# A change to a kernel

A Trainium2 kernel in raw Bass. Each change is traced through the code before it is run; then its result is given, and at the end why.

## The inputs

From the reference program:

~~~python
kernel_name = 'mk_adaln_d2_jaxref_r8_912b45'
~~~

The reference program's inputs, by name, type and shape:

~~~text
L0_attn_x: float32 [2, 2048, 128]
L0_attn_Wq: float32 [128, 128]
L0_attn_Wk: float32 [128, 128]
L0_attn_Wv: float32 [128, 128]
L0_ffn_w_gate: float32 [352, 128]
L0_ffn_w_up: float32 [352, 128]
L0_ffn_w_down: float32 [128, 352]
L0_c: float32 [2, 128]
L0_wmod: float32 [128, 768]
L1_attn_qk: float32 [128, 128]
L1_attn_ov: float32 [128, 128]
L1_ffn_gate_w: float32 [8, 128]
L1_ffn_lb_bias: float32 [8]
L1_ffn_expert_gate_w: float32 [8, 64, 128]
L1_ffn_expert_up_w: float32 [8, 64, 128]
L1_ffn_expert_down_w: float32 [8, 128, 64]
L1_ffn_shared_gate_w: float32 [128, 128]
L1_ffn_shared_up_w: float32 [128, 128]
L1_ffn_shared_down_w: float32 [128, 128]
L1_c: float32 [2, 128]
L1_wmod: float32 [128, 768]
~~~

## The kernel

This version passes the check below. Parts that the changes do not touch are left out, as marked.

~~~python
from contextlib import ExitStack
import concourse.bass as bass
import numpy as np
from concourse import mybir
P = 128
BATCH, SEQ, D = 2, 2048, 128
TILES = SEQ // P
GROUP = 4
GROUPS = TILES // GROUP
BANK = 512
INNER = 352
BLOCK = 16
EXPERTS, EI, SI = 8, 64, 128
PAIRS = EXPERTS // 2
UNITS = PAIRS + 1
K_TILES = -(-INNER // P)
# ... lines 17 to 19 left out
ROUND = 1.5 * 2.0 ** 22
# ... lines 21 to 25 left out
AX = mybir.AxisListType
# ... lines 27 to 38 left out
    tiles = [(j, P) for j in range(i + 1)]
# ... lines 40 to 43 left out
    total, out = 0, {}
# ... lines 45 to 51 left out
SLOTS = 2 * TILES
FP4_PARTS = ((0, 1), (1, GROUP))
FFN_LAG, DOWN_LAG = 6, 8
# ... lines 55 to 90 left out
TURN_AT = {key: n + 1 for n, key in enumerate([(b, *key) for b in range(BATCH) for key in turn_order(b)])}
ALL_TURNS = len(TURN_AT)
# ... lines 93 to 102 left out
def build(nc, x, cos, sin, wq, wk, wv, w_gate, w_up, w_down, c0, wmod0, qk, ov, gate_w, lb_bias,
          e_gate, e_up, e_down, s_gate, s_up, s_down, c1, wmod1, out):
    ctx = ExitStack()
    with ctx:
        def sb(name, shape, dt=F32):
            return ctx.enter_context(nc.sbuf_tensor(name, shape, dt))
        def sem(name):
            return ctx.enter_context(nc.semaphore(name))
        x_sb = sb("x_sb", [P, BATCH * TILES, P])
        rope_cos = sb("rope_cos", [P, SEQ])
        rope_sin = sb("rope_sin", [P, SEQ])
        RAW = ["c", "wq", "wk", "wv", "gate_w"]
        raw = sb("raw", [P, len(RAW), P])
        RAW_AT = {name: n for n, name in enumerate(RAW)}
        moe_raw = sb("moe_raw", [P, 3 * UNITS, P])
        EDGE_TILE = EDGE_FROM // GROUP * GROUP
# ... lines 119 to 137 left out
        COLUMNS = ((0, 0), (0, 1), (1, 0), (1, 1), (1, 3), (1, 4), (1, 5), (0, 2), (0, 5))
        GB1, GA0, GB0 = 6, 7, 8
        mod_col = sb("mod_col", [P, BATCH, len(COLUMNS)])
        ident = sb("ident", [P, P])
        ident_b = sb("ident_b", [P, P], BF16)
        ones = sb("ones", [P, P])
        mask0 = sb("mask0", [P, P + 2], BF16)
        mask1 = sb("mask1", [P, P], BF16)
        unpick = sb("unpick", [P, PAIRS, P], BF16)
        half = sb("half", [P, 2, GROUP])
        priority = sb("priority", [P, EXPERTS])
        bn = sb("bn", [P, 3, GROUP, 6])
        mv = sb("mv", [P, 3, GROUP, 2])
        veps = sb("veps", [P, 3, GROUP])
        rstd = sb("rstd", [P, 3, GROUP])
        minus_mean = sb("minus_mean", [P, 2, GROUP])
# ... lines 154 to 160 stand in the diff
        hT = sb("hT", [P, SEQ])
        hT_all = sb("hT_all", [P, BATCH * SEQ])
        fp4_raw, fp4_abs = hT_all[:, 0:FP4_W], hT_all[:, FP4_W:2 * FP4_W]
        q_parts, k_parts, h_parts = ([sb(f"{n}_high", [P, SEQ], F32R), sb(f"{n}_low", [P, SEQ], F32R)]
                                     for n in ("q", "k", "h"))
        rope_t = sb("rope_t", [P, 4, BANK])
        v_sb = sb("v_sb", [P, TILES, V_W])
# ... lines 168 to 184 left out
        hT_group = sb("hT_group", [P, GROUP * P])
        silu_g = sb("silu_g", [P, 2, INNER])
        hq = sb("hq", [P, 2, INNER])
        hqT = sb("hqT", [P, K_TILES * P])
# ... lines 189 to 210 stand in the diff
        TURN, OUT_AT, GATE, UP = 4, 5, 6, 7
        DOWN = slice(2 * P, 3 * P)
        SUMS = bank(7, 3 * P, 3 * P + 2 * EXPERTS)
# ... lines 214 to 223 left out
        moe_w_loaded = sem("moe_w_loaded")
# ... lines 225 to 234 left out
        xn_ready = sem("xn_ready")
# ... lines 236 to 250 left out
        copied = sem("copied")
# ... lines 252 to 254 left out
        shift_ready = sem("shift_ready")
# ... lines 256 to 270 left out
        logits_ready = sem("logits_ready")
        logits_sum = sem("logits_sum")
        sigm_ready = sem("sigm_ready")
# ... lines 274 to 286 stand in the diff
        moe_product = sem("moe_product")
        moe_h_high = sem("moe_h_high")
        moe_in_high = sem("moe_in_high")
        moe_in_ready = sem("moe_in_ready")
        moe_down = sem("moe_down")
        moe_y_ready = sem("moe_y_ready")
        moe_turned = sem("moe_turned")
        out_ready = sem("out_ready")
# ... lines 295 to 366 left out
        def _(pool):
# ... lines 368 to 415 left out
            for b in range(BATCH):
# ... lines 417 to 471 left out
                for s in range(SLOTS):
# ... lines 473 to 490 left out
                    if s % GROUP == GROUP - 1:
                        scale_and_shift(1 + (at(NORM2_SLOT) is not None), b * 2 * GROUPS + s // GROUP + 1)
                    if at(NORM2_SLOT + 2) is not None:
# ... lines 494 to 501 stand in the diff
            pe.wait_ge(c_loaded, 64)
            pe.transpose(bank(TURN, 0, 2 * BATCH), raw[0:2 * BATCH, RAW_AT["c"], :],
                         ident[0:2 * BATCH, 0:2 * BATCH]).then_inc(setup_pe, 1)
            pe.wait_ge(setup_act, 1)
            for n, (l, chunk) in enumerate(COLUMNS):
                mm = pe.matmul(bank(3, 2 * n, 2 * n + 2), wmod_sb[:, l, chunk * P:(chunk + 1) * P],
                               silu_c[:, 2 * l:2 * l + 2], start=True, stop=True)
            mm.then_inc(setup_pe, 1)
# ... lines 510 to 520 left out
            def keep_clock(free_bank, times):
                for _ in range(times):
                    pe.matmul(bank(free_bank), ident_b[:], unpick[:].rearrange("p q n -> p (q n)"), start=True, stop=True)
# ... lines 524 to 551 left out
            def score_products(s, c):
# ... lines 553 to 574 left out
                mm.then_inc(scores_ready, 1)
            def project_v_of(batch, g, weights):
                for t in range(GROUP):
                    mm = pe.matmul(bank(UP, t * P, (t + 1) * P), hT[:, (g * GROUP + t) * P:(g * GROUP + t + 1) * P],
                                   weights[:, bass.ds(batch, 1), :].rearrange("p a n -> p (a n)"),
                                   start=True, stop=True)
                mm.then_inc(v_proj_ready, 1)
            def first_values_and_scores(b, batch):
                pe.wait_ge(roped, (b + 1) * 4 * GROUPS + 4)
# ... lines 584 to 589 stand in the diff
                def bank_free(key):
                    pe.wait_ge(copied, TURN_AT[b, *key])
                def out_of_bank(key):
                    pe.wait_ge(copied, TURN_AT[b, *key] + 1)
                def turn_group(key):
                    kind, g = key
                    if kind in ("fp4_first", "fp4_rest"):
                        part = int(kind == "fp4_rest")
                        pe.wait_ge(xq_ready, 2 * (b * GROUPS + g) + part + 1)
                        bank_free(key)
                        for t in range(*FP4_PARTS[part]):
                            mm = pe.transpose(bank(TURN, t * P, (t + 1) * P), xq[:, t * P:(t + 1) * P], ident[:])
                        mm.then_inc(turned, 1)
                        return
                    bank_free(key)
                    keep_clock(TURN, WAITED_FOR.get(key, 0))
                    if kind in ("norm0", "next"):
                        pe.wait_ge(xn0_ready, b * GROUPS + g + 1 + (GROUPS if kind == "next" else 0))
                    else:
                        pe.wait_ge(xn_ready, b * len(XN_AT) + XN_AT[key] + 1)
                    turn_normed(g)
# ... lines 611 to 636 left out
                def scores(s, c):
                    layer, i = divmod(s, TILES)
                    done = min(c, len(score_chunks(*divmod(s - 1, TILES))) - 1)
                    pe.wait_ge(exp_done, b * SCORES + SCORES_BEFORE[divmod(s - 1, TILES)] + done + 1)
                    if i % GROUP == 0 and c == 0:
# ... lines 642 to 647 stand in the diff
                def turn_probs(s, c):
                    layer, i = divmod(s, TILES)
                    first, chunk = c * BANK, turn_chunks(layer, i)[c]
                    last = first + sum(size for _, size in chunk)
                    need = max(k for k, (at, w) in enumerate(score_chunks(layer, i)) if at < last)
# ... lines 653 to 725 left out
                def logits(g):
                    out_of_bank(("norm3", g))
                    if g == 0:
                        pe.wait_ge(gu_used, b * TILES + TILES)
                    if b + 1 < BATCH and g >= GROUPS - 2:
                        pe.wait_ge(roped, (b + 1) * 4 * GROUPS + 4)
                    if g < 3:
                        pe.wait_ge(v_ready, b * 2 * GROUPS + GROUPS + min(g + 3, GROUPS))
                    for t in range(GROUP):
                        mm = pe.matmul(bank(UP, t * EXPERTS, (t + 1) * EXPERTS), hT_group[:, t * P:(t + 1) * P],
                                       router_T[:], start=True, stop=True)
                    mm.then_inc(logits_ready, 1)
                for s in range(SLOTS):
# ... lines 739 to 746 left out
                    for c in range(max(n, following - 1)):
# ... lines 748 to 753 left out
                        if c + 1 < following:
                            scores(s + 1, c + 1)
                        if c == min(1, n - 1) and ffn_tile(s, DOWN_LAG) is not None:
                            down(s - DOWN_LAG)
                        if 1 <= c < n:
# ... lines 759 to 840 stand in the diff
            act.activation(silu_c[:], bank(TURN, 0, 2 * BATCH), ACT.Silu).then_inc(setup_act, 1)
            def turned_group(n):
                act.wait_ge(setup_pe, n + 4)
                return bank(TURN + n % GROUP)
            src = turned_group(0)
            for n, (plain, rot) in enumerate(((wqT, wqrT), (wkT, wkrT))):
                cols = src[:, n * P:(n + 1) * P]
# ... lines 848 to 864 left out
            for b in range(BATCH):
                src = turned_group(4 + b).rearrange("p (k n) -> p k n", n=P)
                act.activation(w_dg[:, b, 0:K_TILES - 1, :], src[:, 0:K_TILES - 1, :], ACT.Copy)
                act.activation(w_dg[0:K_SIZE[-1], b, K_TILES - 1, :], src[0:K_SIZE[-1], K_TILES - 1, :],
                               ACT.Copy).then_inc(setup_act, 1)
            def put_v_at(g, n):
# ... lines 871 to 873 left out
                act.activation(v_sb[:, g * GROUP:(g + 1) * GROUP, 0:P],
                               bank(UP).rearrange("p (t d) -> p t d", d=P), ACT.Copy).then_inc(v_ready, 1)
            def first_exp(b):
                start, width = score_chunks(0, 0)[0]
# ... lines 878 to 883 stand in the diff
                def filled(key):
                    act.wait_ge(turned, TURN_AT[b, *key] + 1)
                def copy_group(key):
                    kind, g = key
                    filled(key)
                    if kind in ("fp4_first", "fp4_rest"):
                        a, z = FP4_PARTS[kind == "fp4_rest"]
                        act.activation(xqT[:, a * P:z * P], bank(TURN, a * P, z * P), ACT.Copy).then_inc(copied, 1)
# ... lines 892 to 904 left out
                def normalise(kind, t, g):
                    return act.activation(xn[:, g, t * P:(t + 1) * P], x_sb[:, b * TILES + g * GROUP + t, :], ACT.Identity,
                                          scale=rstd[:, kind, t:t + 1], bias=shift[:, kind, t:t + 1])
# ... lines 908 to 978 left out
                for s in range(SLOTS):
# ... lines 980 to 1000 left out
                            normalise_1(group_at(s, NORM1_SLOT + 1))
                    if s >= FP4_SLOT:
# ... lines 1003 to 1050 stand in the diff
            def link(ins):
                steps[0] += 1
                ins.then_inc(dve_step, 1)
                dve.wait_ge(dve_step, steps[0])
# ... lines 1055 to 1137 left out
            def first_maximum(b):
                start, width = score_chunks(0, 0)[0]
                dve.wait_ge(scores_ready, (b + 1) * SCORES + 1)
# ... lines 1141 to 1146 stand in the diff
                def statistics(kind, t):
                    return dve.bn_stats(bn[:, kind, t % GROUP, :], x_tile(t))
                def normalise(kind, n, g):
                    dve.wait_ge(rstd_ready[kind // 2], b * NORM_GROUPS[kind] + n + 1)
                    for t in range(GROUP):
                        ins = dve.tensor_scalar(xn[:, g, t * P:(t + 1) * P], x_tile(g * GROUP + t), mv[:, kind, t, 0:1],
                                                rstd[:, kind, t:t + 1], ALU.subtract, ALU.mult)
                    return ins
                def normalise_in_slot(s):
                    at = lambda first: group_at(s, first + 1)
                    if early_group(s, NORM0_SLOT + 1) is not None:
                        normalise(2, early_group(s, NORM0_SLOT + 1), early_group(s, NORM0_SLOT + 1)).then_inc(xn0_ready, 1)
                    if at(NORM3_SLOT + 1) is not None:
                        dve.wait_ge(xn_ready, b * len(XN_AT) + XN_AT["norm3", at(NORM3_SLOT + 1)])
                        normalise(0, GROUPS + at(NORM3_SLOT + 1), at(NORM3_SLOT + 1)).then_inc(xn_ready, 1)
# ... lines 1162 to 1248 left out
                def add_down(n):
                    dve.wait_ge(down_ready, b * TILES + n + 1)
                    dve.tensor_tensor(x_tile(n), x_tile(n), bank(OUT_AT, DOWN.start, DOWN.stop),
                                      ALU.add).then_inc(x_ffn, 1)
                    dve.wait_ge(x_ffn, b * TILES + n + 1)
# ... lines 1254 to 1259 stand in the diff
                                      ALU.add).then_inc(logits_sum, 1)
                def q_low(g):
                    cols = slice(g * BANK, (g + 1) * BANK)
                    dve.wait_ge(q_high, b * GROUPS + g + 1)
                    dve.scalar_tensor_tensor(out=q_parts[1][:, cols], in0=bank(GATE), scalar=float(D) ** -0.5,
                                             in1=q_parts[0][:, cols].bitcast(F32), op0=ALU.mult,
                                             op1=ALU.subtract).then_inc(q_ready, 1)
                link(dve.tensor_copy(mod_row_now[:], mod_row[:, bass.ds(b, 1), :, :].rearrange("p a k n -> p (a k) n")))
                for s in range(SLOTS):
# ... lines 1269 to 1274 stand in the diff
                        rotate(early_group(s, K0_SLOT), 0, (GATE, UP))
                    if early_group(s, Q0_SLOT) is not None:
                        rotate(early_group(s, Q0_SLOT), 1, (GATE, UP))
# ... lines 1278 to 1290 left out
                            quantise_h(n)
                    if early_group(s, NORM0_SLOT) is not None:
# ... lines 1293 to 1396 stand in the diff
        "L1_ffn_shared_down_w", "L1_c", "L1_wmod"]
def rope_tables():
# ... lines 1399 to 1401 left out
    scale = np.float32(D ** -0.25)
# ... lines 1403 to 1420 left out
~~~

## The check

Each version is built for the chip and then run in the instruction-level simulator with its race detector on. The run must end, and the outputs must be finite and agree with the reference within bounds. A version can fail by a data race, a semaphore race, a deadlock, NaN or inf, wrong values, a read of memory that it has not written, or a refusal by the build. The simulator fills memory that was never written with NaN and refuses most reads of bytes that still belong to an earlier tile.

## Change 1, to the kernel above

~~~diff
--- before.py
+++ after.py
@@ -154,7 +154,6 @@
         shift = sb("shift", [P, 2, GROUP])
         tick = sb("tick", [P, 1])
         xn = sb("xn", [P, GROUPS, GROUP * P])
-        gb_now = sb("gb_now", [P, 1])
         mod_row_now = sb("mod_row_now", [P, 2, P])
         mod_next = sb("mod_next", [P, len(COLUMNS)])
         mod_now = sb("mod_now", [P, len(COLUMNS)])
@@ -189,22 +188,29 @@
         qh = sb("qh", [P, 3, INNER // BLOCK])
         logits_sb = sb("logits_sb", [P, BATCH * TILES, EXPERTS])
         ALL = BATCH * TILES
-        rt = [hT[:, n * ALL * EXPERTS:(n + 1) * ALL * EXPERTS].rearrange("p (t e) -> p t e", e=EXPERTS)
+        rt = [rope_sin[:, n * ALL * EXPERTS:(n + 1) * ALL * EXPERTS].rearrange("p (t e) -> p t e", e=EXPERTS)
               for n in range(6)]
         rc = sb("rc", [P, 8, ALL])
-        unsel = xn[:].rearrange("p g n -> p (g n)").bitcast(BF16).rearrange("p (t n) -> p t n", n=P)
-        unselT = v_sb[:].rearrange("p t n -> p (t n)")[:, 0:SEQ].bitcast(BF16)
-        totals = sb("totals", [P, 2 * EXPERTS])
-        mean_w = sb("mean_w", [P, 4, EXPERTS])
+        ROUTE_PARTS = ((0, ALL - 2 * GROUP), (ALL - 2 * GROUP, ALL))
+        unsel = sb("unsel", [P, ALL, EXPERTS], BF16)
+        unselT = rope_cos[0:EXPERTS, :].bitcast(BF16)
+        UNSEL_STEP = 8
+        totals = sb("totals", [P, len(ROUTE_PARTS), 2 * EXPERTS])
+        mean_w = sb("mean_w", [P, 2, EXPERTS])
         mean_c = sb("mean_c", [P, PAIRS])
         MOE_DEPTH = 4
+        MOE_UNITS = BATCH * GROUPS * UNITS
+        OUT_LAG = 5
         moe_s, moe_y = (probs[:, 0, n * 2 * BANK:(n + 1) * 2 * BANK].rearrange("p (k n) -> p k n", n=BANK)
                         for n in range(2))
         moe_h = probs[:, 1, :].rearrange("p (k n) -> p k n", n=BANK)
-        moe_h_parts = [t[:].rearrange("p (k n) -> p k n", n=BANK) for t in k_parts]
+        moe_h_parts = [t[:].rearrange("p (k n) -> p k n", n=BANK) for t in h_parts]
         moe_in = q_parts[0][:].rearrange("p (k part n) -> p k part n", part=2, n=BANK)
-        moe_w = [t[:, 0:3 * UNITS * P] for t in h_parts]
+        moe_w = [t[:, 0:3 * UNITS * P] for t in k_parts]
         DOWN_AT = 2 * UNITS * P
+        MOE_W_SLOT, MOE_W_PIECES = TILES + GROUP + 2, [range(a, min(a + GROUP, 3 * UNITS)) for a in range(0, 3 * UNITS, GROUP)]
+        EXP_SLOT, ROUTE_SLOT = SLOTS - 5, SLOTS - 3
+        BY_TANH = 3
         ps = ctx.enter_context(nc.psum_tensor("ps", [P, 8 * BANK], F32))
         def bank(n, a=0, b=BANK, rows=P):
             return ps[0:rows, n * BANK + a:n * BANK + b]
@@ -274,13 +280,12 @@
         unsel_ready = sem("unsel_ready")
         unsel_turned = sem("unsel_turned")
         unselT_ready = sem("unselT_ready")
-        unsel_zeroed = sem("unsel_zeroed")
         moe_w_turned = sem("moe_w_turned")
+        moe_w_high = sem("moe_w_high")
         moe_w_ready = sem("moe_w_ready")
         sums_ready = sem("sums_ready")
         mean_ready = sem("mean_ready")
         totals_ready = sem("totals_ready")
-        gb_ready = sem("gb_ready")
         moe_gu_ready = sem("moe_gu_ready")
         moe_silu = sem("moe_silu")
         moe_h_ready = sem("moe_h_ready")
@@ -494,8 +499,6 @@
                         keys_low(at(NORM2_SLOT + 2))
                     if at(FP4_SLOT) is not None:
                         xq_scaled(at(FP4_SLOT))
-            pool.wait_ge(logits_ready, BATCH * GROUPS)
-            pool.memset(unsel, 0.0).then_inc(unsel_zeroed, 1)
         @block.tensor
         def _(pe):
             pe.wait_ge(consts, 5)
@@ -584,6 +587,59 @@
                 project_v_of(batch, 0, wv_g)
                 pe.wait_ge(q_ready, (b + 1) * Q_READY + 2)
                 score_products(0, 0)
+            def turn_moe_weights(piece):
+                if piece:
+                    pe.wait_ge(moe_w_ready, piece)
+                else:
+                    pe.wait_ge(moe_w_loaded, 16 * 6)
+                for k, n in enumerate(MOE_W_PIECES[piece]):
+                    mm = pe.transpose(bank(3, k * P, (k + 1) * P), moe_raw[:, n, :], ident[:])
+                mm.then_inc(moe_w_turned, 1)
+            def turn_unsel(step, dst):
+                pe.wait_ge(unsel_ready, 1 + (step == 3))
+                if step >= 2:
+                    pe.wait_ge(unselT_ready, step)
+                for k in range(UNSEL_STEP):
+                    tile = bank(dst, k * EI, (k + 1) * EI, EXPERTS).bitcast(BF16)
+                    mm = pe.transpose(tile, unsel[:, step * UNSEL_STEP + k, :], ident_b[:])
+                mm.then_inc(unsel_turned, 1)
+            def moe_gate_up(m):
+                group, u = divmod(m, UNITS)
+                pair = 2 * (m % 2)
+                if m >= 2:
+                    pe.wait_ge(moe_product, m - 1)
+                if u == 0:
+                    pe.wait_ge(moe_in_ready, group + 1)
+                if u == 1:
+                    pe.wait_ge(unselT_ready, group // 2 + 1)
+                if m == 1:
+                    pe.wait_ge(unselT_ready, 2)
+                three_passes(bank(pair), u * P, moe_in[:, group % 2, 0, :], moe_in[:, group % 2, 1, :], True, u == 0)
+                if u:
+                    pe.matmul(bank(pair), unpick[0:EXPERTS, u - 1, :], unselT[:, group * BANK:(group + 1) * BANK],
+                              start=False, stop=True)
+                three_passes(bank(pair + 1), (UNITS + u) * P, moe_in[:, group % 2, 0, :], moe_in[:, group % 2, 1, :],
+                             True, True).then_inc(moe_gu_ready, 1)
+            def three_passes(dst, at, high, low, start, stop):
+                weights = [w[:, at:at + P] for w in moe_w]
+                pe.matmul(dst, weights[0], high, start=start, stop=False)
+                pe.matmul(dst, weights[0], low, start=False, stop=False)
+                return pe.matmul(dst, weights[1], high, start=False, stop=stop)
+            def moe_out(m):
+                group, u = divmod(m, UNITS)
+                pe.wait_ge(moe_h_ready, m + 1)
+                if u == 0 and group >= 1:
+                    pe.wait_ge(moe_y_ready, group)
+                high, low = (t[:, m % MOE_DEPTH, :] for t in moe_h_parts)
+                three_passes(bank(6), DOWN_AT + u * P, high, low, u == 0, u == UNITS - 1).then_inc(moe_down, 1)
+            def turn_y(group):
+                pe.wait_ge(moe_y_ready, group + 1)
+                if group >= 2:
+                    pe.wait_ge(out_ready, group - 1)
+                for t in range(GROUP):
+                    mm = pe.transpose(bank(TURN + group % 2, t * P, (t + 1) * P), moe_y[:, group % 2, t * P:(t + 1) * P],
+                                      ident[:])
+                mm.then_inc(moe_turned, 1)
             pe.wait_ge(setup_dve, 3)
             first_values_and_scores(-1, 0)
             for b in range(BATCH):
@@ -642,6 +698,8 @@
                         pe.wait_ge(q_ready, b * Q_READY + (2 * GROUPS + i // GROUP + 1 if layer else 2 * (i // GROUP) + 2))
                         if layer:
                             pe.wait_ge(keys_ready, b * GROUPS + i // GROUP + 1)
+                        if b + 1 == BATCH and s == SLOTS - GROUP:
+                            pe.wait_ge(moe_w_ready, len(MOE_W_PIECES))
                     if layer == 0 and i % GROUP == GROUP - 1 and i + 1 < TILES and c == 0:
                         pe.wait_ge(q_ready, b * Q_READY + 2 * (i // GROUP) + 3)
                     score_products(s, c)
@@ -759,82 +817,45 @@
                             values(s, c - 1)
                     if group_at(s, LOGIT_SLOT) is not None:
                         logits(group_at(s, LOGIT_SLOT))
+                    if b + 1 == BATCH and 0 <= s - MOE_W_SLOT < len(MOE_W_PIECES):
+                        turn_moe_weights(s - MOE_W_SLOT)
+                    if b + 1 == BATCH and s == SLOTS - 1:
+                        for step in range(2):
+                            turn_unsel(step, 2 + step)
                     values(s, n - 1)
                 pe.wait_ge(logits_sum, b * GROUPS + GROUPS - 1)
                 if b + 1 < BATCH:
                     first_values_and_scores(b, b + 1)
-                keep_clock(GATE, 11 if b + 1 < BATCH else 18)
-                turn_group(("norm3", GROUPS - 1))
-                keep_clock(GATE, 4)
-                if b + 1 < BATCH:
+                    keep_clock(GATE, 11)
+                    turn_group(("norm3", GROUPS - 1))
+                    keep_clock(GATE, 4)
                     pe.wait_ge(v_ready, (b + 1) * 2 * GROUPS + 1)
-                logits(GROUPS - 1)
-            pe.wait_ge(moe_w_loaded, 16 * 6)
-            pe.wait_ge(logits_sum, BATCH * GROUPS)
-            pe.wait_ge(copied, ALL_TURNS + 1)
-            for n in range(3 * UNITS):
-                mm = pe.transpose(bank(4 + n // GROUP, n % GROUP * P, (n % GROUP + 1) * P), moe_raw[:, n, :], ident[:])
-            mm.then_inc(moe_w_turned, 1)
-            keep_clock(3, 17)
-            pe.wait_ge(unsel_ready, 1)
-            for t in range(BATCH * TILES):
-                half_bank = bank(t // 8, (t % 8) * EI, (t % 8 + 1) * EI).bitcast(BF16)
-                mm = pe.transpose(half_bank, unsel[:, t, :], ident_b[:])
-                if t % TILES == TILES - 1:
-                    mm.then_inc(unsel_turned, 1)
-            pe.wait_ge(unselT_ready, 1)
-            keep_clock(0, 10)
-            pe.wait_ge(totals_ready, 1)
-            pe.wait_ge(moe_w_ready, 2)
-            pe.matmul(SUMS, ones[:], totals[:], start=True, stop=True).then_inc(sums_ready, 1)
-            for b in range(BATCH):
-                def moe_gate_up(n):
-                    g, u = divmod(n, UNITS)
-                    pair = 2 * (n % 2)
-                    if n >= 2:
-                        pe.wait_ge(moe_product, b * UNITS * GROUPS + n - 1)
-                    if n < BATCH:
-                        pe.wait_ge(unselT_ready, n + 1)
-                    if u == 0:
-                        pe.wait_ge(moe_in_ready, b * GROUPS + g + 1)
-                    three_passes(bank(pair), u * P, moe_in[:, g % 2, 0, :], moe_in[:, g % 2, 1, :], True, u == 0)
-                    if u:
-                        pe.matmul(bank(pair), unpick[:, u - 1, :], unselT[:, bass.ds(b * SEQ + g * BANK, BANK)],
-                                  start=False, stop=True)
-                    three_passes(bank(pair + 1), (UNITS + u) * P, moe_in[:, g % 2, 0, :], moe_in[:, g % 2, 1, :],
-                                 True, True).then_inc(moe_gu_ready, 1)
-                def three_passes(dst, at, high, low, start, stop):
-                    weights = [w[:, at:at + P] for w in moe_w]
-                    pe.matmul(dst, weights[0], high, start=start, stop=False)
-                    pe.matmul(dst, weights[0], low, start=False, stop=False)
-                    return pe.matmul(dst, weights[1], high, start=False, stop=stop)
-                def moe_out(n):
-                    g, u = divmod(n, UNITS)
-                    pe.wait_ge(moe_h_ready, b * UNITS * GROUPS + n + 1)
-                    if u == 0 and g >= 1:
-                        pe.wait_ge(moe_y_ready, b * GROUPS + g)
-                    high, low = (t[:, n % MOE_DEPTH, :] for t in moe_h_parts)
-                    three_passes(bank(6), DOWN_AT + u * P, high, low, u == 0, u == UNITS - 1).then_inc(moe_down, 1)
-                def turn_y(g):
-                    pe.wait_ge(moe_y_ready, b * GROUPS + g + 1)
-                    if g >= 2:
-                        pe.wait_ge(out_ready, b * GROUPS + g - 1)
-                    for t in range(GROUP):
-                        mm = pe.transpose(bank(TURN + g % 2, t * P, (t + 1) * P), moe_y[:, g % 2, t * P:(t + 1) * P],
-                                          ident[:])
-                    mm.then_inc(moe_turned, 1)
-                N = UNITS * GROUPS
-                LEAD = MOE_DEPTH - 1
-                for n in range(LEAD):
-                    moe_gate_up(n)
-                pe.wait_ge(mean_ready, 1)
-                for n in range(N):
-                    if n + LEAD < N:
-                        moe_gate_up(n + LEAD)
-                    moe_out(n)
-                    if n % UNITS == 1 and n >= UNITS:
-                        turn_y(n // UNITS - 1)
-                turn_y(GROUPS - 1)
+                    logits(GROUPS - 1)
+                else:
+                    moe_gate_up(0)
+                    moe_gate_up(1)
+                    turn_group(("norm3", GROUPS - 1))
+                    moe_gate_up(2)
+                    logits(GROUPS - 1)
+            for m in range(3, OUT_LAG + 2):
+                moe_gate_up(m)
+            moe_out(0)
+            pe.wait_ge(totals_ready, len(ROUTE_PARTS))
+            for part in range(len(ROUTE_PARTS)):
+                mm = pe.matmul(SUMS, ones[:], totals[:, part, :], start=(part == 0), stop=(part == len(ROUTE_PARTS) - 1))
+            mm.then_inc(sums_ready, 1)
+            moe_out(1)
+            for m in range(OUT_LAG + 2, MOE_UNITS + OUT_LAG):
+                if m < MOE_UNITS:
+                    moe_gate_up(m)
+                if m in (UNSEL_STEP, UNSEL_STEP + UNITS):
+                    pe.wait_ge(mean_ready, 1)
+                    turn_unsel(2 + (m > UNSEL_STEP), 7)
+                moe_out(m - OUT_LAG)
+                group, u = divmod(m - OUT_LAG, UNITS)
+                if u == 1 and group:
+                    turn_y(group - 1)
+            turn_y(BATCH * GROUPS - 1)
         @block.scalar
         def _(act):
             act.wait_ge(setup_pe, 1)
@@ -878,6 +899,42 @@
                 act.wait_ge(max_ready, (b + 1) * SLOTS + 1)
                 act.activation(probs[:, 0, start:start + width], ps[:, start:start + width], ACT.Exp,
                                bias=neg_max[:, 0:1]).then_inc(exp_done, 1)
+            def put_moe_weights(piece):
+                n = len(MOE_W_PIECES[piece]) * P
+                act.wait_ge(moe_w_turned, piece + 1)
+                act.activation(moe_w[0][:, piece * BANK:piece * BANK + n], bank(3, 0, n), ACT.Copy).then_inc(moe_w_high, 1)
+            def exp_logits(part):
+                a, z = ROUTE_PARTS[part]
+                act.wait_ge(logits_sum, z // GROUP)
+                act.activation(rt[0][:, a:z, :], logits_sb[:, a:z, :], ACT.Exp, scale=-1.0).then_inc(sigm_ready, 1)
+            def put_unsel(step, src):
+                cols = UNSEL_STEP * P
+                act.wait_ge(unsel_turned, step + 1)
+                act.activation(unselT[:, step * cols:(step + 1) * cols], bank(src, rows=EXPERTS).bitcast(BF16),
+                               ACT.Copy).then_inc(unselT_ready, 1)
+            def silu(m):
+                act.wait_ge(moe_gu_ready, m + 1)
+                if m >= 2:
+                    act.wait_ge(moe_product, m - 1)
+                if m < BY_TANH:
+                    act.activation(moe_s[:, m % 2, :], bank(2 * (m % 2)), ACT.Tanh, scale=0.5).then_inc(moe_silu, 1)
+                else:
+                    act.activation(moe_s[:, m % 2, :], bank(2 * (m % 2)), ACT.Silu).then_inc(moe_silu, 1)
+            def high_part(m):
+                act.wait_ge(moe_product, m + 1)
+                if m >= MOE_DEPTH:
+                    act.wait_ge(moe_down, m - MOE_DEPTH + 1)
+                high, h, u = moe_h_parts[0][:, m % MOE_DEPTH, :], moe_h[:, m % MOE_DEPTH, :], m % UNITS
+                if u:
+                    act.activation(high, h, ACT.Copy, scale=mean_c[:, u - 1:u]).then_inc(moe_h_high, 1)
+                else:
+                    act.activation(high, h, ACT.Copy).then_inc(moe_h_high, 1)
+            def put_y(group):
+                act.wait_ge(moe_down, (group + 1) * UNITS)
+                if group >= 2:
+                    act.wait_ge(moe_turned, group - 1)
+                gate = mod_col[:, group // GROUPS, GB1:GB1 + 1]
+                act.activation(moe_y[:, group % 2, :], bank(6), ACT.Copy, scale=gate).then_inc(moe_y_ready, 1)
             put_v_at(0, 0)
             first_exp(-1)
             for b in range(BATCH):
@@ -1003,48 +1060,45 @@
                         round_ropes(s)
                     if group_at(s, NORM2_SLOT + 1) is not None:
                         normalise_2(group_at(s, NORM2_SLOT + 1))
+                    if b + 1 == BATCH and 0 <= s - MOE_W_SLOT < len(MOE_W_PIECES):
+                        put_moe_weights(s - MOE_W_SLOT)
+                    if b + 1 == BATCH and s == EXP_SLOT:
+                        exp_logits(0)
+                if b + 1 == BATCH:
+                    put_unsel(0, 2)
+                    put_unsel(1, 3)
+                    silu(0)
+                    act.wait_ge(shift_ready, b * 2 * GROUPS + 2 * GROUPS)
+                    for t in range(GROUP):
+                        ins = normalise(0, t, GROUPS - 1)
+                    ins.then_inc(xn_ready, 1)
+                    silu(1)
                 if b + 1 < BATCH:
                     put_v_at(0, (b + 1) * 2 * GROUPS)
                 copy_group(("norm3", GROUPS - 1))
                 if b + 1 < BATCH:
                     first_exp(b)
                 act.wait_ge(copied, TURN_AT[b, "norm3", GROUPS - 1] + 1)
-            act.wait_ge(logits_sum, BATCH * GROUPS)
-            act.activation(rt[0], logits_sb[:], ACT.Sigmoid).then_inc(sigm_ready, 1)
-            act.wait_ge(moe_w_turned, 1)
-            act.activation(moe_w[0][:, 0:DOWN_AT + P], ps[:, 4 * BANK:4 * BANK + DOWN_AT + P],
-                           ACT.Copy).then_inc(moe_w_ready, 1)
-            for n in range(BATCH):
-                act.wait_ge(unsel_turned, n + 1)
-                act.activation(unselT[:, n * SEQ:(n + 1) * SEQ], ps[:, n * SEQ // 2:(n + 1) * SEQ // 2].bitcast(BF16),
-                               ACT.Copy).then_inc(unselT_ready, 1)
-            for b in range(BATCH):
-                N = UNITS * GROUPS
-                def put_y(g):
-                    act.wait_ge(moe_down, b * N + (g + 1) * UNITS)
-                    if g >= 2:
-                        act.wait_ge(moe_turned, b * GROUPS + g - 1)
-                    act.activation(moe_y[:, g % 2, :], bank(6), ACT.Copy, scale=gb_now[:, 0:1]).then_inc(moe_y_ready, 1)
-                def silu(n):
-                    act.wait_ge(moe_gu_ready, b * N + n + 1)
-                    if n >= 2:
-                        act.wait_ge(moe_product, b * N + n - 1)
-                    act.activation(moe_s[:, n % 2, :], bank(2 * (n % 2)), ACT.Silu).then_inc(moe_silu, 1)
-                silu(0)
-                act.activation(gb_now[:], mod_col[:, bass.ds(b, 1), GB1:GB1 + 1].rearrange("p a n -> p (a n)"),
-                               ACT.Copy).then_inc(gb_ready, 1)
-                act.wait_ge(gb_ready, b + 1)
-                for n in range(N):
-                    if n + 1 < N:
-                        silu(n + 1)
-                    act.wait_ge(moe_product, b * N + n + 1)
-                    if n >= MOE_DEPTH:
-                        act.wait_ge(moe_down, b * N + n - MOE_DEPTH + 1)
-                    act.activation(moe_h_parts[0][:, n % MOE_DEPTH, :], moe_h[:, n % MOE_DEPTH, :],
-                                   ACT.Copy).then_inc(moe_h_high, 1)
-                    if n % UNITS == 1 and n > UNITS:
-                        put_y(n // UNITS - 1)
-                put_y(GROUPS - 1)
+            silu(2)
+            exp_logits(1)
+            silu(3)
+            high_part(0)
+            silu(4)
+            silu(5)
+            act.wait_ge(mean_ready, 1)
+            high_part(1)
+            high_part(2)
+            for m in range(6, MOE_UNITS + 3):
+                group, u = divmod(m, UNITS)
+                if u == 0 and group >= 2:
+                    put_y(group - 2)
+                if m < MOE_UNITS:
+                    silu(m)
+                if m in (UNSEL_STEP + 1, UNSEL_STEP + 1 + UNITS):
+                    put_unsel(2 + (m > UNSEL_STEP + 1), 7)
+                high_part(m - 3)
+            for group in range(BATCH * GROUPS - 2, BATCH * GROUPS):
+                put_y(group)
         @block.vector
         def _(dve):
             steps = [0]
@@ -1141,6 +1195,82 @@
                 dve.tensor_reduce(neg_max[:, 0:1], ps[:, start:start + width], AX.X, ALU.max,
                                   negate=True).then_inc(max_ready, 1)
             first_maximum(-1)
+            def moe_weights_low(piece):
+                n = len(MOE_W_PIECES[piece]) * P
+                cols = slice(piece * BANK, piece * BANK + n)
+                dve.wait_ge(moe_w_high, piece + 1)
+                dve.tensor_tensor(moe_w[1][:, cols], bank(3, 0, n), moe_w[0][:, cols].bitcast(F32),
+                                  ALU.subtract).then_inc(moe_w_ready, 1)
+            def routed(part):
+                a, z = ROUTE_PARTS[part]
+                return [t[:, a:z, :] for t in rt], [rc[:, k, a:z] for k in range(8)], z - a
+            def over_experts(t):
+                return t.unsqueeze(2).to_broadcast([P, t.shape[1], EXPERTS])
+            def pick(chosen, values, top, which, key, tiles):
+                link(dve.tensor_reduce(top, values, AX.X, ALU.max))
+                link(dve.tensor_tensor(key, values, over_experts(top), ALU.is_ge))
+                link(dve.tensor_tensor(key, key, priority[:].unsqueeze(1).to_broadcast([P, tiles, EXPERTS]), ALU.mult))
+                link(dve.tensor_reduce(which, key, AX.X, ALU.max))
+                link(dve.tensor_tensor(chosen, key, over_experts(which), ALU.is_equal))
+            def route_first(part):
+                (scores, key, first, _, rest, _), (top1, _, pick1, *_), tiles = routed(part)
+                dve.wait_ge(sigm_ready, part + 1)
+                link(dve.tensor_scalar(scores, scores, 1.0, None, ALU.add))
+                link(dve.reciprocal(scores, scores))
+                pick(first, scores, top1, pick1, key, tiles)
+                link(dve.scalar_tensor_tensor(out=rest, in0=first, scalar=-4.0, in1=scores, op0=ALU.mult, op1=ALU.add))
+            def route_second(part):
+                (_, key, first, second, rest, _), (_, top2, _, pick2, *_), tiles = routed(part)
+                pick(second, rest, top2, pick2, key, tiles)
+                link(dve.tensor_tensor(key, first, second, ALU.add))
+                a, z = ROUTE_PARTS[part]
+                dve.tensor_scalar(unsel[:, a:z, :], key, -1.0, 1.0, ALU.mult, ALU.add).then_inc(unsel_ready, 1)
+            def route_weights(part):
+                (_, key, first, second, rest, weight), (top1, top2, _, _, total, inv, w1, w2), _ = routed(part)
+                link(dve.scalar_tensor_tensor(out=total, in0=top1, scalar=1e-8, in1=top2, op0=ALU.add, op1=ALU.add))
+                link(dve.reciprocal(inv, total))
+                dve.tensor_tensor(w1, top1, inv, ALU.mult)
+                link(dve.tensor_tensor(w2, top2, inv, ALU.mult))
+                dve.tensor_tensor(weight, first, over_experts(w1), ALU.mult)
+                link(dve.tensor_tensor(rest, second, over_experts(w2), ALU.mult))
+                link(dve.tensor_tensor(weight, weight, rest, ALU.add))
+                dve.tensor_reduce(totals[:, part, 0:EXPERTS], weight.rearrange("p t e -> p e t"), AX.X, ALU.add)
+                dve.tensor_reduce(totals[:, part, EXPERTS:2 * EXPERTS], key.rearrange("p t e -> p e t"), AX.X,
+                                  ALU.add).then_inc(totals_ready, 1)
+            def split_input(group):
+                last = BATCH * GROUPS - 1
+                src = hT_group[:] if group == last else hT_all[:, group * BANK:(group + 1) * BANK]
+                high, low = moe_in[:, group % 2, 0, :], moe_in[:, group % 2, 1, :]
+                if group >= 2:
+                    dve.wait_ge(moe_gu_ready, (group - 1) * UNITS)
+                if group == last:
+                    dve.wait_ge(copied, ALL_TURNS + 1)
+                dve.tensor_copy(high, src).then_inc(moe_in_high, 1)
+                dve.wait_ge(moe_in_high, group + 1)
+                dve.tensor_tensor(low, src, high.bitcast(F32), ALU.subtract).then_inc(moe_in_ready, 1)
+            def product(m):
+                s, h, gate, up = moe_s[:, m % 2, :], moe_h[:, m % MOE_DEPTH, :], bank(2 * (m % 2)), bank(2 * (m % 2) + 1)
+                dve.wait_ge(moe_silu, m + 1)
+                if m >= MOE_DEPTH:
+                    dve.wait_ge(moe_h_ready, m - MOE_DEPTH + 1)
+                if m < BY_TANH:
+                    link(dve.scalar_tensor_tensor(out=h, in0=s, scalar=1.0, in1=gate, op0=ALU.add, op1=ALU.mult))
+                    dve.scalar_tensor_tensor(out=h, in0=h, scalar=0.5, in1=up, op0=ALU.mult,
+                                             op1=ALU.mult).then_inc(moe_product, 1)
+                else:
+                    dve.tensor_tensor(h, s, up, ALU.mult).then_inc(moe_product, 1)
+            def low_part(m):
+                (high, low), h, u = (t[:, m % MOE_DEPTH, :] for t in moe_h_parts), moe_h[:, m % MOE_DEPTH, :], m % UNITS
+                dve.wait_ge(moe_h_high, m + 1)
+                if u:
+                    dve.scalar_tensor_tensor(out=low, in0=h, scalar=mean_c[:, u - 1:u], in1=high.bitcast(F32),
+                                             op0=ALU.mult, op1=ALU.subtract).then_inc(moe_h_ready, 1)
+                else:
+                    dve.tensor_tensor(low, h, high.bitcast(F32), ALU.subtract).then_inc(moe_h_ready, 1)
+            def add_y(group):
+                dve.wait_ge(moe_turned, group + 1)
+                tiles = x_sb[:, group * GROUP:(group + 1) * GROUP, :].rearrange("p t d -> p (t d)")
+                dve.tensor_tensor(tiles, tiles, bank(TURN + group % 2), ALU.add).then_inc(out_ready, 1)
             for b in range(BATCH):
                 def x_tile(t, n=1):
                     return x_sb[:, bass.ds(b * TILES + t, n), :].rearrange("p t d -> p (t d)")
@@ -1254,6 +1384,8 @@
                 def take_logits(g):
                     dve.wait_ge(copied, TURN_AT[b, "norm3", g] + 1)
                     dve.tensor_copy(hT_all[:, bass.ds(b * SEQ + g * BANK, BANK)], hT_group[:])
+                    add_bias(g)
+                def add_bias(g):
                     dve.wait_ge(logits_ready, b * GROUPS + g + 1)
                     dve.tensor_tensor(logits_sb[:, bass.ds(b * TILES + g * GROUP, GROUP), :], bank(UP, 0, GROUP * EXPERTS).rearrange(
                         "p (t e) -> p t e", e=EXPERTS), lb_row[:].unsqueeze(1).to_broadcast([P, GROUP, EXPERTS]),
@@ -1269,6 +1401,8 @@
                     following = len(score_chunks(*divmod(s + 1, TILES))) if s + 1 < SLOTS else 0
                     if following:
                         maximum(s + 1, 0)
+                    if b + 1 == BATCH and 0 <= s - MOE_W_SLOT - 1 < len(MOE_W_PIECES):
+                        moe_weights_low(s - MOE_W_SLOT - 1)
                     if group_at(s, Q1_SLOT) is not None:
                         q_low(group_at(s, Q1_SLOT))
                     if early_group(s, K0_SLOT) is not None:
@@ -1293,104 +1427,54 @@
                         norm_0_statistics(early_group(s, NORM0_SLOT))
                     if b + 1 < BATCH and s in (NEXT_SLOT - 2, NEXT_SLOT):
                         first_statistics(BATCH - 1 - b, int(s == NEXT_SLOT), link)
+                    if b + 1 == BATCH and s >= ROUTE_SLOT:
+                        (route_first, route_second, route_weights)[s - ROUTE_SLOT](0)
+                    if b + 1 == BATCH and s == SLOTS - 1:
+                        split_input(0)
+                        split_input(1)
                     finish(s)
                     if group_at(s, FP4_SLOT) is not None:
                         fp4_input(group_at(s, FP4_SLOT))
                     if group_at(s, LOGIT_SLOT) is not None:
                         take_logits(group_at(s, LOGIT_SLOT))
-                normalise_in_slot(SLOTS + 1)
                 if b + 1 < BATCH:
+                    normalise_in_slot(SLOTS + 1)
                     first_maximum(b)
-                take_logits(GROUPS - 1)
-            def over_experts(t):
-                return t.unsqueeze(2).to_broadcast([P, ALL, EXPERTS])
-            def over_tiles(t):
-                return t.unsqueeze(1).to_broadcast([P, ALL, EXPERTS])
-            scores, key, first, second, rest, weight = rt
-            top1, top2, pick1, pick2, total, inv, w1, w2 = (rc[:, k, :] for k in range(8))
-            def pick(chosen, values, top, which):
-                link(dve.tensor_reduce(top, values, AX.X, ALU.max))
-                link(dve.tensor_tensor(key, values, over_experts(top), ALU.is_ge))
-                link(dve.tensor_tensor(key, key, over_tiles(priority[:]), ALU.mult))
-                link(dve.tensor_reduce(which, key, AX.X, ALU.max))
-                link(dve.tensor_tensor(chosen, key, over_experts(which), ALU.is_equal))
-            def split_input(b, g):
-                start = b * SEQ + g * BANK if g < GROUPS else b * -SEQ + (BATCH - 1) * SEQ + (g - GROUPS) * BANK
-                src = hT_all[:, bass.ds(start, BANK)]
-                high, low = moe_in[:, g % 2, 0, :], moe_in[:, g % 2, 1, :]
-                if g >= 2:
-                    dve.wait_ge(moe_gu_ready, b * UNITS * GROUPS + (g - 1) * UNITS)
-                dve.tensor_copy(high, src).then_inc(moe_in_high, 1)
-                dve.wait_ge(moe_in_high, b * GROUPS + g + 1)
-                dve.tensor_tensor(low, src, high.bitcast(F32), ALU.subtract).then_inc(moe_in_ready, 1)
-            dve.wait_ge(sigm_ready, 1)
-            pick(first, scores, top1, pick1)
-            link(dve.scalar_tensor_tensor(out=rest, in0=first, scalar=-4.0, in1=scores, op0=ALU.mult, op1=ALU.add))
-            pick(second, rest, top2, pick2)
-            link(dve.tensor_tensor(key, first, second, ALU.add))
-            dve.wait_ge(unsel_zeroed, 1)
-            dve.tensor_scalar(unsel[:, :, 0:EXPERTS], key, -1.0, 1.0, ALU.mult, ALU.add).then_inc(unsel_ready, 1)
-            dve.wait_ge(moe_w_ready, 1)
-            dve.tensor_tensor(moe_w[1][:, 0:DOWN_AT + P], ps[:, 4 * BANK:4 * BANK + DOWN_AT + P],
-                              moe_w[0][:, 0:DOWN_AT + P].bitcast(F32), ALU.subtract).then_inc(moe_w_ready, 1)
-            link(dve.tensor_tensor(total, top1, top2, ALU.add))
-            link(dve.tensor_scalar(total, total, 1e-8, None, ALU.add))
-            link(dve.reciprocal(inv, total))
-            link(dve.tensor_tensor(w1, top1, inv, ALU.mult))
-            link(dve.tensor_tensor(w2, top2, inv, ALU.mult))
-            link(dve.tensor_tensor(weight, first, over_experts(w1), ALU.mult))
-            link(dve.tensor_tensor(rest, second, over_experts(w2), ALU.mult))
-            link(dve.tensor_tensor(weight, weight, rest, ALU.add))
-            dve.tensor_reduce(totals[:, 0:EXPERTS], weight.rearrange("p t e -> p e t"), AX.X, ALU.add)
-            dve.tensor_reduce(totals[:, EXPERTS:2 * EXPERTS], key.rearrange("p t e -> p e t"), AX.X,
-                              ALU.add).then_inc(totals_ready, 1)
-            split_input(0, 0)
+                    take_logits(GROUPS - 1)
+                else:
+                    for m in range(BY_TANH):
+                        product(m)
+                    add_bias(GROUPS - 1)
+                    route_first(1)
+            product(3)
+            route_second(1)
+            product(4)
+            low_part(0)
+            route_weights(1)
             dve.wait_ge(sums_ready, 1)
-            link(dve.tensor_copy(mean_w[:, 0:2, :].rearrange("p a e -> p (a e)"), SUMS))
-            link(dve.tensor_scalar(mean_w[:, 2, :], mean_w[:, 1, :], 1.0, None, ALU.max))
-            link(dve.reciprocal(mean_w[:, 3, :], mean_w[:, 2, :]))
-            link(dve.tensor_tensor(mean_w[:, 0, :], mean_w[:, 0, :], mean_w[:, 3, :], ALU.mult))
-            by_half = mean_w[:, 0, :].rearrange("p (q a) -> p q a", a=2)
+            link(dve.tensor_scalar(mean_w[:, 0, :], SUMS[:, EXPERTS:2 * EXPERTS], 1.0, None, ALU.max))
+            link(dve.reciprocal(mean_w[:, 1, :], mean_w[:, 0, :]))
+            by_half = lambda t: t.rearrange("p (q a) -> p q a", a=2)
             for a in range(2):
                 rows = slice(a * EI, (a + 1) * EI)
-                link(dve.tensor_copy(mean_c[rows, :], by_half[rows, :, a]))
-            down = slice(DOWN_AT + P, 3 * UNITS * P)
-            scaled = moe_y[:, 0, :]
-            link(dve.tensor_tensor(scaled.rearrange("p (q n) -> p q n", n=P),
-                                   ps[:, 4 * BANK + DOWN_AT + P:4 * BANK + 3 * UNITS * P].rearrange(
-                                       "p (q n) -> p q n", n=P), mean_c[:].unsqueeze(2).to_broadcast([P, PAIRS, P]),
-                                   ALU.mult))
-            link(dve.tensor_copy(moe_w[0][:, down], scaled))
-            dve.tensor_tensor(moe_w[1][:, down], scaled, moe_w[0][:, down].bitcast(F32),
-                              ALU.subtract).then_inc(mean_ready, 1)
-            split_input(0, 1)
-            for b in range(BATCH):
-                N = UNITS * GROUPS
-                def low_part(n):
-                    dve.wait_ge(moe_h_high, b * N + n + 1)
-                    dve.tensor_tensor(moe_h_parts[1][:, n % MOE_DEPTH, :], moe_h[:, n % MOE_DEPTH, :],
-                                      moe_h_parts[0][:, n % MOE_DEPTH, :].bitcast(F32),
-                                      ALU.subtract).then_inc(moe_h_ready, 1)
-                def add_y(g):
-                    dve.wait_ge(moe_turned, b * GROUPS + g + 1)
-                    tiles = x_sb[:, bass.ds(b * TILES + g * GROUP, GROUP), :].rearrange("p t d -> p (t d)")
-                    dve.tensor_tensor(tiles, tiles, bank(TURN + g % 2), ALU.add).then_inc(out_ready, 1)
-                for n in range(N):
-                    dve.wait_ge(moe_silu, b * N + n + 1)
-                    if n >= MOE_DEPTH:
-                        dve.wait_ge(moe_h_ready, b * N + n - MOE_DEPTH + 1)
-                    dve.tensor_tensor(moe_h[:, n % MOE_DEPTH, :], moe_s[:, n % 2, :], bank(2 * (n % 2) + 1),
-                                      ALU.mult).then_inc(moe_product, 1)
-                    if n:
-                        low_part(n - 1)
-                    g, u = divmod(n, UNITS)
-                    if u == 1 and g >= 1:
-                        split_input(b, g + 1)
-                    if u == 3 and g:
-                        add_y(g - 1)
-                low_part(N - 1)
-                add_y(GROUPS - 1)
-                split_input(b, GROUPS + 1)
+                ins = dve.tensor_tensor(mean_c[rows, :], by_half(SUMS[:, 0:EXPERTS])[rows, :, a],
+                                        by_half(mean_w[:, 1, :])[rows, :, a], ALU.mult)
+                if a == 0:
+                    link(ins)
+            ins.then_inc(mean_ready, 1)
+            dve.wait_ge(mean_ready, 1)
+            low_part(1)
+            for m in range(5, MOE_UNITS + OUT_LAG + GROUP):
+                group, u = divmod(m, UNITS)
+                if m < MOE_UNITS:
+                    product(m)
+                if m - 3 < MOE_UNITS:
+                    low_part(m - 3)
+                if u == 1 and group + 1 < BATCH * GROUPS:
+                    split_input(group + 1)
+                if m >= 13 and (m - 13) % UNITS == 0:
+                    add_y((m - 13) // UNITS)
+            add_y(BATCH * GROUPS - 1)
 _INS = ["L0_attn_x", "L0_attn_Wq", "L0_attn_Wk", "L0_attn_Wv", "L0_ffn_w_gate", "L0_ffn_w_up", "L0_ffn_w_down",
         "L0_c", "L0_wmod", "L1_attn_qk", "L1_attn_ov", "L1_ffn_gate_w", "L1_ffn_lb_bias", "L1_ffn_expert_gate_w",
         "L1_ffn_expert_up_w", "L1_ffn_expert_down_w", "L1_ffn_shared_gate_w", "L1_ffn_shared_up_w",
~~~

### Trace

**Step 1. Hunks in order.**
- `gb_now` goes, and `gb_ready` with it.
- `rt` moves from `hT` to `rope_sin`. `unsel` becomes its own [P,32,8] tile and `unselT` becomes 8 rows of `rope_cos`. `totals` gets two parts.
- `moe_h_parts` and `moe_w` swap `h_parts` and `k_parts`.
- `unsel_zeroed` goes with pool's memset and its DVE wait. `moe_w_high` arrives.
- PE: weight turns through bank 3 in slots 22 to 25, unsel turns through banks 2, 3 and later 7, and one flat MoE loop of 40 units.
- ACT: `exp_logits`, `put_unsel`, tanh for m<3, `high_part` with `mean_c`, and the last norm3 normalise.
- DVE: routing in two parts, `split_input`, `product`, `low_part`, `add_y` and a flat loop.

**Step 2. Are the constants consistent?** UNITS=5, so `MOE_UNITS`=2·4·5=40. `MOE_W_PIECES` has sizes 4,4,4,3. `ROUTE_PARTS` is (0,24),(24,32). `rt` needs 6·32·8=1536 of 2048 columns. `unselT` has 4096 bf16 columns for 4096 tokens. Each unsel step fills 8·64=512 words, one bank. All fit.

**Step 3. Is bank 3 free for the weights?** Piece 0 is turned at s=22, when layer 1 is at tile 6 or 7. PE then waits `moe_w_ready, piece`. ACT copies after `moe_w_turned`, and DVE subtracts after `moe_w_high`. Tile 12 is the first at 13·128=1664 columns, reaching past 1536, and its scores wait `moe_w_ready, len(MOE_W_PIECES)` at s=28. DVE's fourth piece is at s=26, before that need. The exact chunk placement is left out; the printed guard matches it.

**Step 4. Can `exp_logits(0)` block for ever?** It waits `logits_sum` 6 after ACT's slot 27. Group 3's logits lie outside the slot loop, while PE waits for `logits_sum` 7 after it, so group 1's take lies at slot 27 or earlier. The slot constant is left out, but these lines bound it. The sigmoid follows from `scale=-1.0`, add 1 and reciprocal.

**Step 5. Last normalise moved to ACT.** Its increment of `xn_ready` follows `shift_ready` 16. That should follow the last group's statistics, which come after DVE's norm3 group 2 increment; pool's own wait is left out. PE's `turn_group` comes after `moe_gate_up(1)`, while ACT normalises before `silu(1)`, so there is no cycle.

**Step 6. First MoE trips.**
- `split_input(0)` and `(1)` at s=31 fill `q_parts[0]`, whose last score reads precede the final maxima.
- `moe_gate_up(0)` needs `moe_in_ready` 1 and uses banks 0, 1. Unit 1 needs `unselT_ready` 2, which empties banks 2, 3.
- Unit 2 needs `moe_product` 1 from `product(0)`, which needs `silu(0)`.
- Unit 6 needs `moe_product` 5, from `product(4)` after `route_second(1)`. That routing started on `sigm_ready` 2, after `logits(3)`. The chain advances.
- `moe_out(0)` uses `low_part(0)`. The SUMS matmuls follow `totals_ready` 2. `mean_ready` releases `high_part(1)`, `low_part(1)` and `moe_out(1)`.

**Step 7. Are operands legal?** Tanh products take one PSUM input each: gate first, then up. The PSUM page of the Trainium skill says a VectorE instruction may take at most one tensor from PSUM. The `mean_c` quotient pairs SUMS with SBUF `mean_w`. The transpose of [128,8] bf16 writes [8,128] bf16, and only 8 rows are read. The unpick matmul has K=8 on both operands.

**Step 8. Middle trips and reuse.**
- At m=8 PE waits `mean_ready` before writing bank 7; ACT empties it at m=9. At m=13 PE waits `unselT_ready` 3; ACT empties at m=14. Group 4 needs 3 and group 6 needs 4.
- `put_y(0)` is at ACT m=10 after `moe_down` 5, which PE reaches at m=9. `moe_out(5)` waits `moe_y_ready` 1, and `turn_y(0)` is at m=11.
- `product(6)` reuses a `moe_h` slot after `moe_h_ready` 3. `split_input(2)` waits `moe_gu_ready` 5. These close.

**Step 9. Do the tails each run once?**
- PE: m goes to 44, so `moe_out(39)` is the last, the loop turns groups 0 to 6, and `turn_y(7)` follows. Eight turns in all.
- ACT: m goes to 42; `u == 0` gives `put_y` for groups 0 to 5 at m=10, 15, 20, 25, 30, 35, and for `group-2`=6 at m=40. The closing loop is `range(BATCH * GROUPS - 2, BATCH * GROUPS)`, hence 6 and 7. Group 6 would then be put twice.

Checking m=10: divmod gives group 2, so `put_y(0)`; m=35 gives group 7, so `put_y(5)`; m=40 gives group 8, so `put_y(6)`. The range is `range(6, MOE_UNITS + 3)`, so m=40 is included. `put_y(6)` indeed runs at m=40 and again after the loop.

**Step 10. Effect of the repeated `put_y(6)`.** At m=40 it waits `moe_down` 35 and increments `moe_y_ready` to 7. That lets PE start `moe_out(35)`, the first of group 7 into bank 6, through `pe.wait_ge(moe_y_ready, group)` with group=7. ACT's second `put_y(6)` again waits only `moe_down` 35 and `moe_turned` 5. It comes after `high_part(39)`, which waits `moe_down` 36, so PE has already overwritten bank 6 with group 7's start. The second put reads bank 6 while `moe_out(36)` onward may write it, and nothing orders them. The PSUM page says two engines on one bank and quadrant at once collide.

It also raises `moe_y_ready` to 8, so `turn_y(7)` may begin before the true `put_y(7)`. It rewrites `moe_y[:, 0, :]`, which `turn_y(6)` reads at PE m=41 with `moe_y_ready` awaited only to 7. That is an unordered write against a read.

**Step 11. DVE's tail.** `range(5, MOE_UNITS + OUT_LAG + GROUP)` is 5 to 48. `add_y` runs at m=13, 18, …, 43, 48, hence groups 0 to 7; m=48 gives 35/5=7. The closing `add_y(BATCH * GROUPS - 1)` adds group 7 again. Its wait, `moe_turned` 8, is already met. `out_ready` reaches 9, though the passing version produced 8. The output store's lines are left out, but an unchanged wait can ask for no more than 8. So a store of group 7 is not ordered against the second add, and any value that ends up doubled is also wrong.

**Step 12. Weighing.** Nothing before the tail fails on the printed lines. The earliest fault is the second `put_y(6)`: ACT reads bank 6 and rewrites `moe_y[:, 0, :]` with no wait that covers PE's work on either. The second `add_y(7)` is a further unordered write to `x_sb`. Wrong numbers in the last groups would follow too, but the unordered accesses come first under a race detector. The forecast is a data race.

Verdict before the run: it fails with a data race (chance of passing: 3 in 100).

### Result

The version deadlocked.

~~~text
DeadlockException: Deadlock detected!
simulate(): machine quiescent with 17 timeline(s) still parked — deadlock:
  core 0 I-4527: parked on SemWait { wait: SyncWait { sync_type: semaphore, id: 174, ant_name: Some("moe_product"), wait_mode: sem_ge_imm, wait_value: Some(5), wait_reg: None }, receive_overhead_ns: 12 }
  core 0 I-6346: parked on SemWait { wait: SyncWait { sync_type: semaphore, id: 169, ant_name: Some("mean_ready"), wait_mode: sem_ge_imm, wait_value: Some(1), wait_reg: None }, receive_overhead_ns: 4 }
  core 0 I-8893: parked on SemWait { wait: SyncWait { sync_type: semaphore, id: 173, ant_name: Some("moe_h_ready"), wait_mode: sem_ge_imm, wait_value: Some(1), wait_reg: None }, receive_overhead_ns: 7 }
[cut]
~~~

## Trying a fix

The message, cut after three waits, shows `moe_product` at least 5, `mean_ready` at least 1 and `moe_h_ready` at least 1. The last is `product(4)`: with `MOE_DEPTH` 4 it waits `m - MOE_DEPTH + 1` = 1. Only `low_part(0)` gives that count, and change 1 queues it behind `product(4)` on the same engine. `moe_gate_up(6)` then lacks the fifth product, and ACT waits before `high_part(1)` for `mean_ready`, which DVE raises later. `low_part(0)` must come first; dropping the wait would let the product overwrite `moe_h` slot 0 while it is still needed. The tail also repeats work: `put_y(6)` runs at m=40 and again after the loop, `add_y(7)` at m=48 and again. Steps 9 and 11 found these; each must run once.

~~~diff
--- before.py
+++ after.py
@@ -1098,6 +1098,5 @@
                     put_unsel(2 + (m > UNSEL_STEP + 1), 7)
                 high_part(m - 3)
-            for group in range(BATCH * GROUPS - 2, BATCH * GROUPS):
-                put_y(group)
+            put_y(BATCH * GROUPS - 1)
         @block.vector
         def _(dve):
@@ -1449,6 +1448,6 @@
             product(3)
             route_second(1)
+            low_part(0)
             product(4)
-            low_part(0)
             route_weights(1)
             dve.wait_ge(sums_ready, 1)
@@ -1475,5 +1474,4 @@
                 if m >= 13 and (m - 13) % UNITS == 0:
                     add_y((m - 13) // UNITS)
-            add_y(BATCH * GROUPS - 1)
 _INS = ["L0_attn_x", "L0_attn_Wq", "L0_attn_Wk", "L0_attn_Wv", "L0_ffn_w_gate", "L0_ffn_w_up", "L0_ffn_w_down",
         "L0_c", "L0_wmod", "L1_attn_qk", "L1_attn_ov", "L1_ffn_gate_w", "L1_ffn_lb_bias", "L1_ffn_expert_gate_w",
~~~

`low_part(0)` needs `high_part(0)`, which follows `silu(3)` and needs only three gate-and-up units more than the first and two products, so the swap brings no cycle. `product(4)` then finds its slot free and `moe_gate_up(6)` proceeds. `moe_y_ready` and `out_ready` each end at 8. The steady loop's waits close when recounted. The remaining risk is a race or a value error in the later units, which the deadlock kept from running. Chance of passing: 82 in 100.

The patched version passed the check.

The run confirms that the patched version passes; it was not run on a chip. The reordering cures the wait cycle and keeps the guard on `moe_h`; `product(4)` now queues behind `low_part(0)`'s wait. No run tested the `put_y` or `add_y` hunk alone, so the run does not show that either was needed. The forecast's "needs only" is false: `exp_logits(1)` precedes `high_part(0)`, and its `act.wait_ge(logits_sum, z // GROUP)` asks for 8.

## Why change 1 failed

A wait on an in-order queue can be met only by an increment that does not stand behind it there. The rule comes from the code's own wait and increment, together with the Trainium skill's TensorE page, which calls the VectorE queue strict FIFO.

Before the change, `low_part(n - 1)` followed each `product(n)` after the first, a lag of one in a ring of four. The hang page lists unsatisfiable semaphore waits as a cause, so a chip would hang too (not run).

The trace in hindsight. Step 6 went wrong. It said `moe_product` 5 comes "from `product(4)` after `route_second(1)`" and that "The chain advances", without expanding `product(4)`'s own wait, at the first m for which `if m >= MOE_DEPTH:` is true.

Step 8 did apply the formula, to `product(6)` and `moe_h_ready` 3, but skipped the first trip where it holds. Step 12's "Nothing before the tail fails" is therefore false, and so is its "The earliest fault is the second `put_y(6)`": `product(4)` parks DVE before the tail is reached.

The counts of steps 9 to 11 hold: `put_y(6)` and `add_y(7)` were each called twice. The patched version has neither repeat. The failing run stopped before reaching them, so the race they were forecast to cause was never tested.

To carry over. When a change reorders calls on one in-order queue, expand each call's waits, around a ring of buffers from the first index that reuses a slot, and check that the increment each wait needs is not issued later on that same queue and does not depend on anything that is.
